# A change to a kernel

A Trainium2 kernel in raw Bass. Each change is traced through the code before it is run; then its result is given, and at the end why.

## The inputs

From the reference program:

~~~python
kernel_name = 'mk_prb_d1_jaxref_r4_92fa31'
~~~

The reference program's inputs, by name, type and shape:

~~~text
L0_attn_x: float32 [2, 1024, 512]
L0_attn_Wq: float32 [512, 512]
L0_attn_Wk: float32 [512, 512]
L0_attn_Wv: float32 [512, 512]
L0_attn_Wo: float32 [512, 512]
L0_ffn_router_weight: float32 [8, 512]
L0_ffn_e_score_correction_bias: float32 [8]
L0_ffn_gate_w: float32 [8, 352, 512]
L0_ffn_up_w: float32 [8, 352, 512]
L0_ffn_down_w: float32 [8, 512, 352]
L0_ffn_shared_gate_w: float32 [704, 512]
L0_ffn_shared_up_w: float32 [704, 512]
L0_ffn_shared_down_w: float32 [512, 704]
~~~

## The kernel

This version passes the check below. Parts that the changes do not touch are left out, as marked.

~~~python
import concourse.bass as bass
from concourse import mybir
from contextlib import ExitStack
F32 = mybir.dt.float32
F32R = mybir.dt.float32r
BF16 = mybir.dt.bfloat16
I32 = mybir.dt.int32
ALU = mybir.AluOpType
ACT = mybir.ActivationFunctionType
AX = mybir.AxisListType
B, S, D = 2, 1024, 512
T = B * S
H, DK = 16, 32
P = 128
NT = T // P
KC = D // P
TBW = 512
NTB = T // TBW
E, F = 8, 352
NSH = 2
NST = (2 * T + E * (P - 1)) // P
NSLOT = NST * P
FCH = [(0, 128), (128, 128), (256, 96)]
NORM_SLOTS, YS = 4, 4
FIRST_AT = [1, 6, 11]
ROW_SLOTS, GS = 8, 4
# ... lines 27 to 29 left out
MASKED = -1e30
def wait(eng, sem, value):
    if not (isinstance(value, int) and value <= 0):
        eng.wait_ge(sem, value)
def pipeline(eng, count, unroll, stages, back=0):
    deepest = max(lag for lag, _ in stages)
    first = max(1, -(-(deepest + back) // unroll))
    last = count // unroll
    def step(i, c):
        for lag, stage in stages:
            turn, at = divmod(c - lag, unroll)
            if isinstance(i, int):
                if 0 <= unroll * (i + turn) + at < count:
                    stage(i + turn, at)
            else:
                stage(i + turn, at)
    for i in range(min(first, last)):
        for c in range(unroll):
            step(i, c)
    if last > first:
        with eng.Fori(first, last) as i:
            for c in range(unroll):
                step(i, c)
    for c in range(count - unroll * last + deepest):
        step(last + c // unroll, c % unroll)
def moe_attention_kernel(nc, x, wqk, wv, wo, router, bias, gate, up, down, sgate, sup, sdown, out):
# ... lines 56 to 59 left out
    xn_dram = nc.dram_tensor("xn_rows", [T + P, D], F32, kind="Internal").ap()
    slots_dram = nc.dram_tensor("slots", [NSLOT, 2], F32, kind="Internal").ap()
    xt_dram = nc.dram_tensor("xt_blocks", [NTB, P, 2, KC, TBW], F32, kind="Internal").ap()
    with ExitStack() as ctx:
        ident = ctx.enter_context(nc.sbuf_tensor("ident", [P, P], F32))
        slot_of = ctx.enter_context(nc.sbuf_tensor("slot_of", [P, NT, 2], I32))
        entry = ctx.enter_context(nc.sbuf_tensor("entry", [P, NT, 2, 2], F32))
# ... lines 67 to 72 stand in the diff
            return [ctx.enter_context(nc.semaphore(f"{name}{k}")) for k in range(n)]
# ... lines 74 to 76 left out
        qk_stored = counters("qk_stored", 2)
        (xt_stored,) = counters("xt_stored", 1)
        y_stored = counters("y_stored", YS)
        rows = ctx.enter_context(nc.sbuf_tensor("rows", [P, ROW_SLOTS], I32))
        rows_ready, experts_ready = counters("routed_input", 2)
# ... lines 82 to 84 left out
        with ExitStack() as shared_ctx:
# ... lines 86 to 89 left out
            chosen, weight, earlier_of = [
                shared_ctx.enter_context(nc.sbuf_tensor(name, [P, NT, E], F32))
                for name in ("chosen", "weight", "earlier_of")]
            count_of = shared_ctx.enter_context(nc.sbuf_tensor("count_of", [P, 1, E], F32))
            with nc.sbuf_tensor("xt_hi", [P, KC, T], F32R) as xt_hi, \
                    nc.sbuf_tensor("xt_lo", [P, KC, T], F32R) as xt_lo:
# ... lines 96 to 100 left out
            attend_phase(nc, x, ident, qk_hi, qk_lo, v_dram, row_dram, xt_dram, shared_w, sgate,
                         sup, sdown, chosen, weight, earlier_of, count_of, slot_of, entry,
                         slot_table, expert_of, slots_dram, out, work, qk_stored, xt_stored)
# ... lines 104 to 112 stand in the diff
    def sbuf(name, shape, dt=F32):
        return ctx.enter_context(nc.sbuf_tensor(name, shape, dt))
    def psum(name, shape):
        return ctx.enter_context(nc.psum_tensor(name, shape, F32))
    def sem(name):
        return ctx.enter_context(nc.semaphore(name))
# ... lines 119 to 124 left out
    at = len(FCH) * e
# ... lines 126 to 128 left out
def norm_phase(nc, x, wv, xt_hi, xt_lo, ident, v_dram, xn_dram, out, work, v_stored,
               xn_stored, zeros_stored, router, r_hi, r_lo, passed):
    with ExitStack() as ctx:
        sbuf, psum, sem = allocator(nc, ctx)
        U = NORM_SLOTS
# ... lines 134 to 145 left out
        r_raw = sbuf("r_raw", [P, KC, E])
# ... lines 147 to 156 left out
        wv_hi_ready = sem("wv_hi_ready")
        wv_lo_ready = sem("wv_lo_ready")
# ... lines 159 to 167 left out
        hi_ready = sem("hi_ready")
# ... lines 169 to 176 stand in the diff
        with nc.Block() as block:
# ... lines 178 to 209 left out
            def _(dve):
# ... lines 211 to 255 left out
                def split_wv(i, c):
                    if isinstance(i, int) and i == 0 and c == 0:
                        dve.wait_ge(wv_hi_ready, 1)
                        nc.vector.tensor_tensor(wv_lo[:, :, :], wv_raw[:, :, :],
                                                wv_hi[:, :, :].bitcast(F32),
                                                ALU.subtract).then_inc(wv_lo_ready, 1)
# ... lines 262 to 270 stand in the diff
                    if isinstance(i, int) and i == 0 and c == 0:
                        act.wait_ge(wv_loaded, 16)
                        nc.scalar.activation(wv_hi[:, :, :], wv_raw[:, :, :],
                                             ACT.Copy).then_inc(wv_hi_ready, 1)
# ... lines 275 to 290 left out
                def v_hi(i, c):
# ... lines 292 to 294 left out
                    nc.scalar.activation(v_stage[:, c, :, 0:DK],
                                         ps_v[c][:, :].rearrange("p (h d) -> p h d", h=H),
# ... lines 297 to 303 stand in the diff
                def transpose(i, c):
# ... lines 305 to 327 left out
def project_phase(nc, wqk, r_hi, r_lo, bias, xt_hi, xt_lo, ident, chosen, weight, earlier_of, count_of,
                  shared_w, sgate, sup, sdown, qk_hi, qk_lo, work, norm_stored, zeros_stored,
                  qk_stored, xt_dram, xt_stored):
    with ExitStack() as ctx:
        sbuf, psum, sem = allocator(nc, ctx)
        U = 2
        CH = 2 * D // P
# ... lines 335 to 343 left out
        sd_raw = sbuf("sd_raw", [P, len(FCH), D])
        bias_b = sbuf("bias_b", [P, 1, E])
        score = sbuf("score", [P, NT, E])
# ... lines 347 to 354 left out
        earlier = sbuf("earlier", [P, P], BF16)
# ... lines 356 to 362 left out
        stored = qk_stored
# ... lines 364 to 372 left out
        q_lo_ready = sem("q_lo_ready")
# ... lines 374 to 383 stand in the diff
            @block.sync
# ... lines 385 to 440 left out
            def _(pe):
# ... lines 442 to 468 left out
                        last.then_inc(q_done, 1)
# ... lines 470 to 476 stand in the diff
                            later = NT - 1 - t
# ... lines 478 to 486 left out
            def _(pool):
                nc.gpsimd.memset(ones[:, :], 1.0).then_inc(ones_ready, 1)
# ... lines 489 to 495 stand in the diff
# ... lines 496 to 524 left out
# ... lines 525 to 541 stand in the diff
                    t = U * i + c
                    wait(dve, w_hi_ready, t + 1)
                    nc.vector.tensor_tensor(w_lo[:, c], w_raw[:, c], w_hi[:, c].bitcast(F32),
                                            ALU.subtract).then_inc(w_lo_ready, 1)
# ... lines 546 to 592 left out
def attend_phase(nc, x, ident, q_hi, q_lo, v_dram, row_dram, xt_dram, shared_w, sgate, sup, sdown,
                 chosen, weight, earlier_of, count_of, slot_of, entry, slot_table, expert_of,
                 slots_dram, out, attended, qk_stored, xt_stored):
    HS = 4
    NB = 12
    HEADS = B * H
    STEPS = HEADS * NB
    QT = S // P
    ROWS = 3 * DK
    VW = 2 * DK + 2
    BLOCKS = [(0, 0), (0, 2), (0, 1), (0, 3),
              (1, 0), (1, 6), (1, 1), (1, 5), (1, 2), (1, 7), (1, 3), (1, 4)]
    PIECES = [(t, k0, min(TBW, P * (t + 1) - k0)) for t, k0 in (
        (6, 0), (5, 0), (6, TBW), (7, 0), (7, TBW), (2, 0), (4, 0), (3, 0), (1, 0), (0, 0),
        (4, TBW), (5, TBW))]
# ... lines 608 to 615 stand in the diff
# ... lines 616 to 618 left out
    DIAGONAL = [n for n, (qb, kt) in enumerate(BLOCKS) if kt >= 4 * qb]
    def span(n):
        qb, kt = BLOCKS[n]
        first = max(0, (kt - 4 * qb) * P)
        return first, TBW - first
    def count(of, s):
        return len(of) * (s // NB) + sum(n <= s % NB for n in of)
    NF = len(FCH)
# ... lines 627 to 631 left out
    def step_cost(s):
# ... lines 633 to 642 stand in the diff
            cost += 270
        return cost
# ... lines 645 to 668 left out
    with ExitStack() as ctx:
        sbuf, psum, sem = allocator(nc, ctx)
        qs = sbuf("qs", [P, HS, S], F32R)
        ks = sbuf("ks", [P, HS, S], F32R)
# ... lines 673 to 681 stand in the diff
        o_copy = sbuf("o_copy", [VW, 2, TBW])
        o_part = sbuf("o_part", [P, 4, DK])
        o_sum = sbuf("o_sum", [P, 4, DK])
        o_inv = sbuf("o_inv", [P, 4, 1])
# ... lines 686 to 691 left out
        hid = sbuf("hid", [P, TBW])
# ... lines 693 to 702 left out
        started = sbuf("started", [P, NST, E])
        slot = sbuf("slot", [P, NT, E])
# ... lines 705 to 711 stand in the diff
        ps_o = psum("ps_o", [P, TBW])
        ps_x = psum("ps_x", [P, TBW])
        ps_ot = ps_x[:, 0:4 * VW].rearrange("p (q w) -> p q w", q=4)
# ... lines 715 to 719 left out
        row_loaded = [sem(f"row_loaded{n}") for n in range(2)]
        consts_ready = sem("consts_ready")
        consts_zeroed = sem("consts_zeroed")
        m_done = sem("m_done")
        m_read = sem("m_read")
        max_ready = sem("max_ready")
# ... lines 726 to 732 left out
# ... lines 733 to 741 stand in the diff
# ... lines 742 to 747 left out
        y_done = sem("y_done")
# ... lines 749 to 755 left out
        d_hi_ready = sem("d_hi_ready")
        d_lo_ready = sem("d_lo_ready")
# ... lines 758 to 767 left out
        with nc.Block() as block:
            @block.sync
            def _(sp):
# ... lines 771 to 776 stand in the diff
                        sp.dma_start(qs[at, c, :].bitcast(F32), q_src[h * DK:(h + 1) * DK, cols]
# ... lines 778 to 805 left out
                def load_gate_up(k):
                    f0, w = FCH[k]
                    wait(sp, gu_lo_ready, 2 * k)
                    for n, src in enumerate((sgate, sup)):
                        sp.dma_start(gu_raw[:, n, :, 0:w], src[1, :, :, f0:f0 + w]
                                     ).then_inc(gu_raw_loaded, 16)
# ... lines 812 to 819 stand in the diff
                    if g == 1:
                        sp.wait_ge(table_padded, 1)
                        sp.dma_start(slots_dram.rearrange("(j p) a -> p j a", p=P),
                                     slot_table[:, :, :]).then_inc(pads_stored, 16)
# ... lines 824 to 840 left out
            def _(pool):
# ... lines 842 to 958 left out
                nc.gpsimd.memset(scratch, 0.0).then_inc(consts_zeroed, 1)
                pool.wait_ge(consts_zeroed, 1)
                nc.gpsimd.affine_select(out=scratch, in_=scratch, compare_op=ALU.is_ge,
                                        fill=MASKED, base=0, pattern=[[1, P]],
                                        channel_multiplier=-1).then_inc(consts_zeroed, 1)
# ... lines 964 to 969 stand in the diff
                    if n in LO_POOL:
                        first, w = span(n)
# ... lines 972 to 987 left out
            def _(act):
# ... lines 989 to 1041 left out
                def split_shared(s):
# ... lines 1043 to 1049 left out
                    for k in DOWN_SPLIT_AT.get(s, ()):
                        f0, w = FCH[k]
                        act.wait_ge(y_done, 4 * (LAST + 1))
                        act.wait_ge(d_raw_loaded, 16 * (k + 1))
# ... lines 1054 to 1060 stand in the diff
                    gate_tanh(s)
# ... lines 1062 to 1064 left out
            def _(dve):
                def maximum(s):
                    g, c = s // NB, s // NB % HS
                    t, k0, w = PIECES[s % NB]
# ... lines 1069 to 1077 stand in the diff
                                                maxima[:, c, QT:QT + 4],
                                                ALU.max).then_inc(max_ready, 1)
                def lo(s):
# ... lines 1081 to 1089 left out
                def normalize(s):
# ... lines 1091 to 1097 left out
                    wait(dve, o_ready, o)
# ... lines 1099 to 1111 stand in the diff
                                            ALU.mult).then_inc(o_ready, 1)
                def gate(s):
# ... lines 1114 to 1143 left out
                def split_shared(s):
# ... lines 1145 to 1151 left out
                    for k in DOWN_SPLIT_AT.get(s - 1, ()):
                        f0, w = FCH[k]
                        dve.wait_ge(d_hi_ready, k + 1)
                        nc.vector.tensor_tensor(sd_lo[0:w, k, :], d_raw[0:w, k, :],
                                                sd_hi[0:w, k, :].bitcast(F32),
                                                ALU.subtract).then_inc(d_lo_ready, 1)
# ... lines 1158 to 1170 stand in the diff
                turned = {"rows": 0, "outputs": 0}
                def maximum(s):
                    g, c = s // NB, s // NB % HS
                    t, k0, w = PIECES[s % NB]
# ... lines 1175 to 1187 stand in the diff
                    g, c = s // NB, s // NB % HS
# ... lines 1189 to 1287 left out
                def shared(s):
                    for f in range(FILLED[s], FILLED[s + 1]):
                        unit, m = divmod(f, PER_UNIT)
                        if m < UP_END[-1]:
# ... lines 1292 to 1304 stand in the diff
              slot_table, rows, rows_ready, xn_dram, gathered, passed, expert_loaded):
    with ExitStack() as ctx:
        sbuf, psum, sem = allocator(nc, ctx)
        U = YS
        R = 2
# ... lines 1310 to 1316 left out
        ps_y = [psum(f"ps_ay{n}", [P, D]) for n in range(R)]
# ... lines 1318 to 1325 left out
        y_done = sem("a_y_done")
        added = sem("a_added")
        with nc.Block() as block:
# ... lines 1329 to 1400 left out
            def _(pe):
# ... lines 1402 to 1409 left out
                def multiply(i, c):
# ... lines 1411 to 1414 left out
                    for k in range(KC):
                        if isinstance(i, int) and i == 0 and c == 0:
                            pe.wait_ge(wo_lo_ready, k + 1)
                        for a, b in ((a_hi, wo_hi), (a_hi, wo_lo), (a_lo, wo_hi)):
                            last = nc.tensor.matmul(ps_y[c % R][:, :], a[:, c % R, k, :], b[:, k, :],
                                                    start=(n == 0), stop=(n == 3 * KC - 1))
# ... lines 1421 to 1427 stand in the diff
        U = ROW_SLOTS
        R = GS
        NF = len(FCH)
        xg = work[:, 0:R, :]
        y = work[:, R:2 * R, :]
        X = 2
# ... lines 1434 to 1443 stand in the diff
        ps_g = [psum(f"ps_rg{n}", [P, TBW]) for n in range(2)]
        ps_u = [psum(f"ps_ru{n}", [P, TBW]) for n in range(2)]
        ps_h = psum("ps_ht", [P, NF, P])
        ps_y = [psum(f"ps_ry{n}", [P, D]) for n in range(2)]
# ... lines 1448 to 1452 left out
        w_used = sem("rw_used")
# ... lines 1454 to 1460 stand in the diff
        def expert(eng, j):
# ... lines 1462 to 1467 stand in the diff
                for e in range(E):
                    sp.wait_ge(expert_loaded[e % len(FIRST_AT)], 64 * (e // len(FIRST_AT) + 1))
                    sp.sem_inc(experts_ready, 1)
# ... lines 1471 to 1474 left out
            def _(pool):
# ... lines 1476 to 1485 left out
                def scatter(i, c):
                    j = U * i + c
                    if isinstance(j, int) and j == 0:
                        for n in range(YS):
                            pool.wait_ge(y_stored[n], 16 * (NT // YS))
                    wait(pool, scattered, 16 * j)
                    wait(pool, y_ready, j + 1)
                    pool.sem_inc(passed, 1)
# ... lines 1494 to 1500 stand in the diff
                def turn_x(i, c):
                    j = U * i + c
                    wait(act, x_turned, j + 1)
                    wait(act, w_used, KC * (j - X + 1))
# ... lines 1505 to 1518 left out
                def gate_unit(i, c):
                    j = U * i + c
                    wait(act, w_used, KC * (j + 1))
# ... lines 1522 to 1529 stand in the diff
# ... lines 1530 to 1536 left out
                def hidden(i, c):
                    j = U * i + c
                    wait(dve, silu_ready, j + 1)
                    wait(dve, h_turned, j - HR + 1)
                    nc.vector.tensor_tensor(hid[:, c % HR, :], ps_u[c % 2][:, 0:F], silu[:, c % HR, :],
# ... lines 1542 to 1552 stand in the diff
                    wait(dve, scattered, 16 * (j - R + 1))
                    nc.vector.tensor_scalar(y[:, c % R, :], ps_y[c % 2][:, :],
# ... lines 1555 to 1561 left out
                def weights_lo(i, c, ks):
                    j = U * i + c
                    e = expert(dve, j)
                    for k in ks:
                        wait(dve, w_hi_ready, KC * j + k + 1)
                        nc.vector.tensor_tensor(w_lo[:, k, :], chunk(e, k),
                                                w_hi[:, k, :].bitcast(F32),
                                                ALU.subtract).then_inc(w_lo_ready, 1)
                def first_chunks(i, c):
# ... lines 1571 to 1578 stand in the diff
                    j = U * i + c
                    wait(pe, gathered[c % R], 16 * (U // R * i + c // R + 1))
# ... lines 1581 to 1585 left out
                def gate_up(i, c):
# ... lines 1587 to 1589 left out
                    for k in range(KC):
                        wait(pe, w_lo_ready, KC * j + k + 1)
                        for n, ps in enumerate((ps_g, ps_u)):
                            for a, b in ((xg_hi, w_hi), (xg_hi, w_lo), (xg_lo, w_hi)):
                                last = nc.tensor.matmul(
                                    ps[c % 2][:, 0:F], a[:, c % X, k, :], b[:, k, n * F:(n + 1) * F],
                                    start=(k == 0 and a is xg_hi and b is w_hi),
                                    stop=(k == KC - 1 and a is xg_lo))
                        last.then_inc(w_used, 1)
# ... lines 1599 to 1620 stand in the diff
# ... lines 1621 to 1659 left out
~~~

## The check

Each version is built for the chip and then run in the instruction-level simulator with its race detector on. The run must end, and the outputs must be finite and agree with the reference within bounds. A version can fail by a data race, a semaphore race, a deadlock, NaN or inf, wrong values, a read of memory that it has not written, or a refusal by the build. The simulator fills memory that was never written with NaN and refuses most reads of bytes that still belong to an earlier tile.

## Change 1, to the kernel above

~~~diff
--- before.py
+++ after.py
@@ -67,6 +67,7 @@
         slot_table = ctx.enter_context(nc.sbuf_tensor("slot_table", [P, NST, 2], F32))
         expert_of = ctx.enter_context(nc.sbuf_tensor("expert_of", [P, NST], I32))
         work = ctx.enter_context(nc.sbuf_tensor("work", [P, NT, D], F32))
+        work_at = nc.sbuf_base - NT * D * 4
         r_hi = ctx.enter_context(nc.sbuf_tensor("r_hi", [P, KC, E], F32R))
         r_lo = ctx.enter_context(nc.sbuf_tensor("r_lo", [P, KC, E], F32R))
         def counters(name, n):
@@ -104,9 +105,10 @@
         with nc.sbuf_tensor("gu_sb", [P, E * KC, 2 * F], F32) as gu_sb, \
                 nc.sbuf_tensor("d_sb", [P, E * len(FCH), D], F32) as d_sb, \
                 nc.sbuf_tensor("y_tile", [P, YS, D], F32) as y_tile:
+            y_at = nc.sbuf_base - YS * D * 4
             out_phase(nc, wo, gate, up, down, ident, work, gu_sb, d_sb, out, y_tile, y_stored,
                       slot_table, rows, rows_ready, xn_dram, gathered, passed, expert_loaded)
-            routed_phase(nc, gate, up, down, ident, gu_sb, d_sb, slot_table, expert_of, xn_dram,
+            routed_phase(nc, work_at, y_at, gate, up, down, ident, gu_sb, d_sb, slot_table, expert_of, xn_dram,
                          work, out, y_stored, rows, rows_ready, gathered, passed, expert_loaded,
                          experts_ready)
 def allocator(nc, ctx):
@@ -169,8 +171,6 @@
         lo_ready = sem("lo_ready")
         v_done = sem("v_done")
         r_loaded = sem("r_loaded")
-        r_hi_ready = sem("r_hi_ready")
-        r_lo_ready = sem("r_lo_ready")
         v_hi_ready = sem("v_hi_ready")
         v_lo_ready = sem("v_lo_ready")
         zeros_ready = sem("zeros_ready")
@@ -262,9 +262,9 @@
                 pipeline(dve, NT, U, [
                     (1, invert), (0, statistics), (1, scale), (2, lo), (0, mean_and_variance),
                     (2, split_wv), (4, v_lo), (0, add_eps), (2, save_lo)], back=U)
-                dve.wait_ge(r_hi_ready, 1)
+                dve.wait_ge(wv_hi_ready, 2)
                 nc.vector.tensor_tensor(r_lo[:, :, :], r_raw[:, :, :], r_hi[:, :, :].bitcast(F32),
-                                        ALU.subtract).then_inc(r_lo_ready, 1)
+                                        ALU.subtract).then_inc(wv_lo_ready, 1)
             @block.scalar
             def _(act):
                 def split_wv(i, c):
@@ -297,7 +297,7 @@
                                          ACT.Copy).then_inc(v_hi_ready, 1)
                 pipeline(act, NT, U, [(0, root), (1, hi), (1, split_wv), (1, save_hi), (3, v_hi)])
                 act.wait_ge(r_loaded, 16)
-                nc.scalar.activation(r_hi[:, :, :], r_raw[:, :, :], ACT.Copy).then_inc(r_hi_ready, 1)
+                nc.scalar.activation(r_hi[:, :, :], r_raw[:, :, :], ACT.Copy).then_inc(wv_hi_ready, 1)
             @block.tensor
             def _(pe):
                 pe.wait_ge(ident_ready, 1)
@@ -374,10 +374,8 @@
         routing = sem("routing")
         weighing = sem("weighing")
         shared_loaded = sem("shared_loaded")
-        shared_hi_ready = sem("shared_hi_ready")
-        shared_lo_ready = sem("shared_lo_ready")
+        shared_split = sem("shared_split")
         ones_ready = sem("ones_ready")
-        earlier_ready = sem("earlier_ready")
         chosen_ready = sem("chosen_ready")
         ranks_done = sem("ranks_done")
         with nc.Block() as block:
@@ -470,7 +468,7 @@
                 def ranks(i, c):
                     if isinstance(i, int) and i == 2 and c == 1:
                         pe.wait_ge(chosen_ready, 1)
-                        pe.wait_ge(earlier_ready, 1)
+                        pe.wait_ge(ones_ready, 2)
                         nc.tensor.matmul(ps_rank[:, :, :], earlier[:, :], chosen_bf[:, :, :], start=True,
                                          stop=False)
                         for t in range(NT - 1):
@@ -489,7 +487,7 @@
                 pool.wait_ge(ones_ready, 1)
                 nc.gpsimd.affine_select(out=earlier[:, :], in_=ones[:, :], compare_op=ALU.is_gt,
                                         fill=0.0, base=0, pattern=[[1, P]],
-                                        channel_multiplier=-1).then_inc(earlier_ready, 1)
+                                        channel_multiplier=-1).then_inc(ones_ready, 1)
                 steps = [0]
                 def then(instruction):
                     steps[0] += 1
@@ -525,17 +523,17 @@
                 pool.wait_ge(shared_loaded, 64)
                 w = FCH[-1][1]
                 for n, (raw, (hi, lo)) in enumerate(zip((sg_raw, su_raw), shared_w)):
-                    nc.gpsimd.tensor_copy(hi[:, :, :], raw[:, :, :]).then_inc(shared_hi_ready, 1)
-                    pool.wait_ge(shared_hi_ready, n + 1)
+                    nc.gpsimd.tensor_copy(hi[:, :, :], raw[:, :, :]).then_inc(shared_split, 1)
+                    pool.wait_ge(shared_split, 2 * n + 1)
                     nc.gpsimd.tensor_tensor(lo[:, :, :], raw[:, :, :], hi[:, :, :].bitcast(F32),
-                                            ALU.subtract).then_inc(shared_lo_ready, 1)
+                                            ALU.subtract).then_inc(shared_split, 1)
                 hi, lo = shared_w[2]
                 for n, part in ((2, (slice(0, P), slice(0, 2))), (3, (slice(0, w), slice(2, 3)))):
                     at = (*part, slice(0, D))
-                    nc.gpsimd.tensor_copy(hi[at], sd_raw[at]).then_inc(shared_hi_ready, 1)
-                    pool.wait_ge(shared_hi_ready, n + 1)
+                    nc.gpsimd.tensor_copy(hi[at], sd_raw[at]).then_inc(shared_split, 1)
+                    pool.wait_ge(shared_split, 2 * n + 1)
                     nc.gpsimd.tensor_tensor(lo[at], sd_raw[at], hi[at].bitcast(F32),
-                                            ALU.subtract).then_inc(shared_lo_ready, 1)
+                                            ALU.subtract).then_inc(shared_split, 1)
             @block.vector
             def _(dve):
                 def split(i, c):
@@ -608,8 +606,8 @@
     AHEAD = 2 * NB
     LO_DVE = [4, 8]
     LO_POOL = [n for n in range(NB) if n not in LO_DVE]
-    EXP, HI, LO, VALUE = AHEAD + 1, AHEAD + 2, AHEAD + 3, AHEAD + 7
-    COPY, TURN, NORM = VALUE, VALUE + 2, VALUE + 3
+    EXP, HI, LO, VALUE = AHEAD, AHEAD + 1, AHEAD + 2, AHEAD + 6
+    COPY, TURN, NORM = VALUE + 1, VALUE + 2, VALUE + 3
     ROW = NB + 2
     DEEPEST = NORM
     ALL = STEPS + DEEPEST + 8
@@ -633,10 +631,10 @@
         cost = 0.0
         if s < STEPS:
             t, k0, w = PIECES[s % NB]
-            cost += w / 2.25 + (40 if k0 + w == P * (t + 1) else 0)
+            cost += w / 2.25
         if 0 <= s - AHEAD < STEPS:
             n = (s - AHEAD) % NB
-            cost += span(n)[1] / 2.25 + (40 if n in DIAGONAL else 0)
+            cost += span(n)[1] / 2.25 + (60 if n in DIAGONAL else 0)
         if 0 <= s - VALUE < STEPS:
             cost += 2 * span((s - VALUE) % NB)[1] / 2.25
         if 0 <= s - TURN < STEPS and (s - TURN) % NB in ENDS:
@@ -673,9 +671,11 @@
         vs = sbuf("vs", [P, HS, QT, VW], F32R)
         late = sbuf("late", [P, P], F32R)
         eye = sbuf("eye", [P, P], F32R)
+        causal = sbuf("causal", [P, TBW])
         maxima = sbuf("maxima", [P, HS, QT + 4])
         row_stage = sbuf("row_stage", [QT, HS, P], F32R)
         NP, NPH, NPL = 4, 6, 5
+        NM = 2
         prob = sbuf("prob", [P, NP, TBW])
         prob_hi = sbuf("prob_hi", [P, NPH, TBW], F32R)
         prob_lo = sbuf("prob_lo", [P, NPL, TBW], F32R)
@@ -705,7 +705,6 @@
         pick = sbuf("pick", [P, NT, E])
         before = sbuf("before", [P, NT, E])
         slot_ab = sbuf("slot_ab", [P, NT, 2])
-        NM = 2
         ps_m = [psum(f"ps_m{n}", [P, TBW]) for n in range(NM)]
         NS = 2
         ps_s = [psum(f"ps_s{n}", [P, TBW]) for n in range(NS)]
@@ -733,9 +732,7 @@
         pv_done = sem("pv_done")
         o_copied = sem("o_copied")
         o_turned = sem("o_turned")
-        part_ready = sem("part_ready")
-        sum_ready = sem("sum_ready")
-        inv_ready = sem("inv_ready")
+        normalizing = sem("normalizing")
         o_ready = sem("o_ready")
         xt_loaded = sem("xt_loaded")
         gate_done = sem("gate_done")
@@ -771,6 +768,10 @@
                 def load_head(g):
                     c, h, b = g % HS, g // B, g % B
                     wait(sp, s_done, NB * (g - HS + 1))
+                    if g % (B * P // DK) == 0:
+                        for chunk in (h * DK // P, (D + h * DK) // P):
+                            n = len(qk_stored)
+                            sp.wait_ge(qk_stored[chunk % n], 32 * (chunk // n + 1))
                     cols = slice(b * S, (b + 1) * S)
                     for n, (q_src, k_src) in enumerate(((q_hi, q_hi), (q_hi, q_lo), (q_lo, q_hi))):
                         at = slice(n * DK, (n + 1) * DK)
@@ -812,8 +813,6 @@
                 def load_shared_down(k):
                     f0, w = FCH[k]
                     sp.dma_start(d_raw[0:w, k, :], sdown[1, f0:f0 + w, :]).then_inc(d_raw_loaded, 16)
-                for stored in qk_stored:
-                    sp.wait_ge(stored, 32 * (2 * D // P // len(qk_stored)))
                 for g in range(HEADS + 4):
                     if g < HEADS:
                         load_head(g)
@@ -964,6 +963,12 @@
                 pool.wait_ge(consts_zeroed, 2)
                 nc.gpsimd.tensor_copy(late[:, :], scratch).then_inc(consts_ready, 1)
                 nc.gpsimd.tensor_copy(eye[:, :], ident[:, :]).then_inc(consts_ready, 1)
+                nc.gpsimd.memset(causal[:, :], 0.0).then_inc(consts_zeroed, 1)
+                pool.wait_ge(consts_zeroed, 3)
+                nc.gpsimd.affine_select(out=causal[:, TBW - P:], in_=causal[:, TBW - P:],
+                                        compare_op=ALU.is_ge, fill=MASKED, base=0,
+                                        pattern=[[-1, P]], channel_multiplier=1
+                                        ).then_inc(consts_ready, 1)
                 placing_steps = place()
                 def lo(s):
                     n = s % NB
@@ -1054,7 +1059,7 @@
                         nc.scalar.activation(sd_hi[0:w, k, :], d_raw[0:w, k, :],
                                              ACT.Copy).then_inc(d_hi_ready, 1)
                 for s in range(ALL):
-                    for lag, stage in ((EXP, exp), (ROW + 1, row), (COPY, copy_o), (HI, hi),
+                    for lag, stage in ((COPY, copy_o), (EXP, exp), (ROW + 1, row), (HI, hi),
                                        (ROW + 6, load_row)):
                         if 0 <= s - lag < STEPS:
                             stage(s - lag)
@@ -1069,9 +1074,15 @@
                     dve.wait_ge(m_done, s + 1)
                     if s % NB == 0:
                         wait(dve, row_turned, g - HS + 1)
-                    at = t if k0 + w == P * (t + 1) else QT + t - 4
-                    nc.vector.reduce_max(maxima[:, c, at:at + 1], ps_m[s % NM][:, 0:w],
-                                         AX.X).then_inc(m_read, 1)
+                    if s == 0:
+                        dve.wait_ge(consts_ready, 5)
+                    if k0 + w == P * (t + 1):
+                        nc.vector.tensor_tensor_reduce(
+                            ps_m[s % NM][:, 0:w], ps_m[s % NM][:, 0:w], causal[:, TBW - w:], 1.0, MASKED,
+                            ALU.add, ALU.max, maxima[:, c, t:t + 1]).then_inc(m_read, 1)
+                    else:
+                        nc.vector.reduce_max(maxima[:, c, QT + t - 4:QT + t - 3],
+                                             ps_m[s % NM][:, 0:w], AX.X).then_inc(m_read, 1)
                     if s % NB == NB - 1:
                         dve.wait_ge(m_read, s + 1)
                         nc.vector.tensor_tensor(maxima[:, c, 4:QT], maxima[:, c, 4:QT],
@@ -1099,13 +1110,12 @@
                     if o == 0:
                         for stored in qk_stored:
                             dve.wait_ge(stored, 32 * (2 * D // P // len(qk_stored)))
-                    nc.vector.reciprocal(o_inv[:, :, :], ps_ot[:, :, 2 * DK:2 * DK + 1]).then_inc(inv_ready, 1)
-                    nc.vector.tensor_copy(o_part[:, :, :], ps_ot[:, :, DK:2 * DK]).then_inc(part_ready, 1)
-                    dve.wait_ge(part_ready, o + 1)
+                    nc.vector.reciprocal(o_inv[:, :, :], ps_ot[:, :, 2 * DK:2 * DK + 1]).then_inc(normalizing, 1)
+                    nc.vector.tensor_copy(o_part[:, :, :], ps_ot[:, :, DK:2 * DK]).then_inc(normalizing, 1)
+                    dve.wait_ge(normalizing, 3 * o + 2)
                     nc.vector.tensor_tensor(o_sum[:, :, :], ps_ot[:, :, 0:DK], o_part[:, :, :],
-                                            ALU.add).then_inc(sum_ready, 1)
-                    dve.wait_ge(inv_ready, o + 1)
-                    dve.wait_ge(sum_ready, o + 1)
+                                            ALU.add).then_inc(normalizing, 1)
+                    dve.wait_ge(normalizing, 3 * o + 3)
                     tiles = slice(b * QT + 4 * half, b * QT + 4 * half + 4)
                     nc.vector.tensor_tensor(attended[:, tiles, h * DK:(h + 1) * DK], o_sum[:, :, :],
                                             o_inv[:, :, :].broadcast_to([P, 4, DK]),
@@ -1158,13 +1168,13 @@
                 nc.vector.memset(ks[ROWS:ROWS + 1, :, :].bitcast(F32), 1.0).then_inc(consts_ready, 1)
                 nc.vector.memset(vs[:, :, :, 2 * DK:].bitcast(F32), 1.0).then_inc(consts_ready, 1)
                 for s in range(ALL):
-                    for lag, stage in ((NORM, normalize), (0, maximum), (LO, lo)):
-                        if 0 <= s - lag < STEPS:
-                            stage(s - lag)
                     gate(s)
                     hidden(s)
                     hidden_lo(s)
                     add(s)
+                    for lag, stage in ((NORM, normalize), (0, maximum), (LO, lo)):
+                        if 0 <= s - lag < STEPS:
+                            stage(s - lag)
                     split_shared(s)
             @block.tensor
             def _(pe):
@@ -1175,13 +1185,9 @@
                     if s % NB == 0:
                         pe.wait_ge(head_loaded[c], 96 * (g // HS + 1))
                     wait(pe, m_read, s - NM + 1)
-                    diagonal = k0 + w == P * (t + 1)
-                    last = nc.tensor.matmul(ps_m[s % NM][:, 0:w], qs[0:ROWS, c, t * P:(t + 1) * P],
-                                            ks[0:ROWS, c, k0:k0 + w], start=True, stop=not diagonal)
-                    if diagonal:
-                        last = nc.tensor.matmul(ps_m[s % NM][:, w - P:w], late[:, :], eye[:, :],
-                                                start=False, stop=True)
-                    last.then_inc(m_done, 1)
+                    nc.tensor.matmul(ps_m[s % NM][:, 0:w], qs[0:ROWS, c, t * P:(t + 1) * P],
+                                     ks[0:ROWS, c, k0:k0 + w], start=True, stop=True
+                                     ).then_inc(m_done, 1)
                 def turn_row(s):
                     if s % NB != 0:
                         return
@@ -1292,13 +1298,13 @@
                             gate_or_up(unit, m)
                         else:
                             down(unit, m - UP_END[-1])
-                pe.wait_ge(consts_ready, 4)
+                pe.wait_ge(consts_ready, 5)
                 for s in range(ALL):
-                    for lag, stage in ((0, maximum), (AHEAD, score)):
+                    for lag, stage in ((AHEAD, score), (VALUE, value)):
                         if 0 <= s - lag < STEPS:
                             stage(s - lag)
                     shared(s)
-                    for lag, stage in ((TURN, turn_o), (VALUE, value), (ROW, turn_row)):
+                    for lag, stage in ((TURN, turn_o), (0, maximum), (ROW, turn_row)):
                         if 0 <= s - lag < STEPS:
                             stage(s - lag)
 def out_phase(nc, wo, gate, up, down, ident, attended, gu_sb, d_sb, out, y_tile, y_stored,
@@ -1421,7 +1427,7 @@
                             n += 1
                     last.then_inc(y_done, 1)
                 pipeline(pe, NT, U, [(0, turn), (1, multiply)])
-def routed_phase(nc, gate, up, down, ident, gu_sb, d_sb, slot_table, expert_of, xn_dram, work, out,
+def routed_phase(nc, work_at, y_at, gate, up, down, ident, gu_sb, d_sb, slot_table, expert_of, xn_dram, work, out,
                  y_stored, rows, rows_ready, gathered, passed, expert_loaded, experts_ready):
     with ExitStack() as ctx:
         sbuf, psum, sem = allocator(nc, ctx)
@@ -1434,10 +1440,17 @@
         xg_hi = sbuf("xg_hi", [P, X, KC, P], F32R)
         xg_lo = sbuf("xg_lo", [P, X, KC, P], F32R)
         HR = 2
-        units = work[:, 3 * R:4 * R, :].rearrange("p a d -> p (a d)")
-        silu, hid = [units[:, n * HR * F:(n + 1) * HR * F].rearrange("p (u f) -> p u f", u=HR)
+        free = work_at + 2 * R * D * 4
+        hid_t_hi, hid_t_lo = [
+            nc.alloc_sbuf_tensor_at(f"hid_t{n}", [P, NF, P], F32R, offset=free + n * NF * P * 4)
+            for n in range(2)]
+        free += 2 * NF * P * 4
+        d_hi = nc.alloc_sbuf_tensor_at("rd_hi", [P, NF, D], F32R, offset=free)
+        d_lo = nc.alloc_sbuf_tensor_at("rd_lo", [P, NF, D], F32R, offset=y_at)
+        free += NF * D * 4
+        silu, hid = [nc.alloc_sbuf_tensor_at(f"units{n}", [P, HR, F], F32, offset=free + n * HR * F * 4)
                      for n in range(2)]
-        hid_t = work[:, 2 * R:2 * R + HR, 0:NF * P].rearrange("p u (k t) -> p u k t", k=NF)
+        assert free + 2 * HR * F * 4 <= work_at + NT * D * 4
         w_hi = sbuf("rw_hi", [P, KC, 2 * F], F32R)
         w_lo = sbuf("rw_lo", [P, KC, 2 * F], F32R)
         ps_t = psum("ps_xt", [P, KC, P])
@@ -1454,7 +1467,12 @@
         silu_ready = sem("rsilu_ready")
         hid_ready = sem("rhid_ready")
         h_turned = sem("h_turned")
-        h_ready = sem("h_ready")
+        h_hi_ready = sem("h_hi_ready")
+        h_lo_ready = sem("h_lo_ready")
+        d_hi_ready = sem("rd_hi_ready")
+        d_lo_ready = sem("rd_lo_ready")
+        d_last_ready = sem("rd_last_ready")
+        d_used = sem("rd_used")
         y_done = sem("ry_done")
         y_ready = sem("y_ready")
         scattered = sem("scattered")
@@ -1462,6 +1480,8 @@
             return eng.value_load(expert_of[0:1, bass.ds(j, 1)], min_val=0, max_val=E - 1)
         def chunk(e, k):
             return gu_sb[:, bass.ds(e * KC + k, 1), :].rearrange("p a f -> p (a f)")
+        def down_chunk(e, k):
+            return d_sb[0:FCH[k][1], bass.ds(e * NF + k, 1), :].rearrange("p a d -> p (a d)")
         with nc.Block() as block:
             @block.sync
             def _(sp):
@@ -1494,7 +1514,15 @@
                     nc.gpsimd.indirect_dma_start(
                         out, bass.IndirectOffsetOnAxis(rows[:, c:c + 1], 0), y[:, c % R, :], None,
                         compute_op=ALU.add).then_inc(scattered, 16)
-                pipeline(pool, NST, U, [(0, gather), (3, scatter)])
+                def down_lo(i, c):
+                    j = U * i + c
+                    e = expert(pool, j)
+                    for k in range(NF - 1):
+                        wait(pool, d_hi_ready, NF * j + k + 1)
+                        nc.gpsimd.tensor_tensor(d_lo[:, k, :], down_chunk(e, k),
+                                                d_hi[:, k, :].bitcast(F32),
+                                                ALU.subtract).then_inc(d_lo_ready, 1)
+                pipeline(pool, NST, U, [(0, gather), (2, down_lo), (3, scatter)])
                 pool.wait_ge(scattered, 16 * NST)
             @block.scalar
             def _(act):
@@ -1522,8 +1550,30 @@
                     wait(act, hid_ready, j - HR + 1)
                     nc.scalar.activation(silu[:, c % HR, :], ps_g[c % 2][:, 0:F], ACT.Silu
                                          ).then_inc(silu_ready, 1)
-                pipeline(act, NST, U, [(0, turn_x), (0, first_chunks), (1, gate_unit), (0, last_chunk)],
-                         back=R)
+                def turn_h(i, c):
+                    j = U * i + c
+                    w = FCH[-1][1]
+                    wait(act, h_turned, j + 1)
+                    wait(act, y_done, j)
+                    nc.scalar.activation(hid_t_hi[:, 0:2, :], ps_h[:, 0:2, :],
+                                         ACT.Copy).then_inc(h_hi_ready, 1)
+                    nc.scalar.activation(hid_t_hi[0:w, 2, :], ps_h[0:w, 2, :],
+                                         ACT.Copy).then_inc(h_hi_ready, 1)
+                def down_hi(i, c):
+                    j = U * i + c
+                    e = expert(act, j)
+                    act.wait_ge(experts_ready, e + 1)
+                    for k, (f0, w) in enumerate(FCH):
+                        if k < NF - 1:
+                            wait(act, d_used, (NF - 1) * (j - 1) + k + 1)
+                        else:
+                            wait(act, y_done, j)
+                        nc.scalar.activation(d_hi[0:w, k, :], down_chunk(e, k),
+                                             ACT.Copy).then_inc(d_hi_ready, 1)
+                for n in range(YS):
+                    act.wait_ge(y_stored[n], 16 * (NT // YS))
+                pipeline(act, NST, U, [(2, turn_h), (2, down_hi), (0, turn_x), (0, first_chunks),
+                                       (1, gate_unit), (0, last_chunk)], back=R)
             @block.vector
             def _(dve):
                 def row_numbers(i, c):
@@ -1542,11 +1592,20 @@
                                             ALU.mult).then_inc(hid_ready, 1)
                 def turn_h(i, c):
                     j = U * i + c
-                    wait(dve, h_turned, j + 1)
-                    wait(dve, y_done, j - HR + 1)
-                    nc.vector.tensor_copy(hid_t[:, c % HR, 0:2, :], ps_h[:, 0:2, :]).then_inc(h_ready, 1)
                     w = FCH[-1][1]
-                    nc.vector.tensor_copy(hid_t[0:w, c % HR, 2, :], ps_h[0:w, 2, :]).then_inc(h_ready, 1)
+                    wait(dve, h_hi_ready, 2 * (j + 1))
+                    for rows_of, ks in ((P, slice(0, 2)), (w, slice(2, 3))):
+                        nc.vector.tensor_tensor(hid_t_lo[0:rows_of, ks, :], ps_h[0:rows_of, ks, :],
+                                                hid_t_hi[0:rows_of, ks, :].bitcast(F32),
+                                                ALU.subtract).then_inc(h_lo_ready, 1)
+                def last_down_lo(i, c):
+                    j = U * i + c
+                    e = expert(dve, j)
+                    w = FCH[-1][1]
+                    wait(dve, d_hi_ready, NF * (j + 1))
+                    nc.vector.tensor_tensor(d_lo[0:w, NF - 1, :], down_chunk(e, NF - 1),
+                                            d_hi[0:w, NF - 1, :].bitcast(F32),
+                                            ALU.subtract).then_inc(d_last_ready, 1)
                 def weigh(i, c):
                     j = U * i + c
                     wait(dve, y_done, j + 1)
@@ -1571,8 +1630,9 @@
                     weights_lo(i, c, range(KC - 1))
                 def last_chunk(i, c):
                     weights_lo(i, c, [KC - 1])
-                pipeline(dve, NST, U, [(0, row_numbers), (4, turn_h), (2, x_lo), (2, first_chunks),
-                                       (3, hidden), (2, last_chunk), (4, weigh)], back=U)
+                pipeline(dve, NST, U, [(0, row_numbers), (4, turn_h), (4, last_down_lo), (2, x_lo),
+                                       (2, first_chunks), (3, hidden), (2, last_chunk),
+                                       (4, weigh)], back=U)
             @block.tensor
             def _(pe):
                 def turn_x(i, c):
@@ -1599,22 +1659,27 @@
                 def turn_h(i, c):
                     j = U * i + c
                     wait(pe, hid_ready, j + 1)
-                    wait(pe, h_ready, 2 * j)
+                    wait(pe, h_lo_ready, 2 * j)
                     for k, (f0, w) in enumerate(FCH):
                         last = nc.tensor.transpose(ps_h[0:w, k, :], hid[:, c % HR, f0:f0 + w], ident[:, :])
                     last.then_inc(h_turned, 1)
                 def down(i, c):
                     j = U * i + c
-                    e = expert(pe, j)
-                    pe.wait_ge(experts_ready, e + 1)
-                    wait(pe, h_ready, 2 * (j + 1))
+                    wait(pe, h_lo_ready, 2 * (j + 1))
                     wait(pe, y_ready, j - 1)
                     for k, (f0, w) in enumerate(FCH):
-                        last = nc.tensor.matmul(
-                            ps_y[c % 2][:, :], hid_t[0:w, c % HR, k, :],
-                            d_sb[0:w, bass.ds(e * NF + k, 1), :].rearrange("p a d -> p (a d)"),
-                            start=(k == 0), stop=(k == NF - 1))
-                    last.then_inc(y_done, 1)
+                        if k < NF - 1:
+                            wait(pe, d_lo_ready, (NF - 1) * j + k + 1)
+                        else:
+                            wait(pe, d_last_ready, j + 1)
+                        for a, b in ((hid_t_hi, d_hi), (hid_t_hi, d_lo), (hid_t_lo, d_hi)):
+                            last = nc.tensor.matmul(ps_y[c % 2][:, :], a[0:w, k, :], b[0:w, k, :],
+                                                    start=(k == 0 and a is hid_t_hi and b is d_hi),
+                                                    stop=(k == NF - 1 and a is hid_t_lo))
+                        if k == NF - 1:
+                            last.then_inc(y_done, 1)
+                        else:
+                            last.then_inc(d_used, 1)
                 pipeline(pe, NST, U, [(2, turn_h), (0, turn_x), (1, gate_up), (2, down)], back=R)
 def kernel(L0_attn_x, L0_attn_Wq, L0_attn_Wk, L0_attn_Wv, L0_attn_Wo, L0_ffn_router_weight,
            L0_ffn_e_score_correction_bias, L0_ffn_gate_w, L0_ffn_up_w, L0_ffn_down_w,
~~~

### Trace

1. The hunks, in the diff's order:
- `work_at`, `y_at`: byte addresses of `work` and `y_tile`, passed to `routed_phase`.
- norm: router split moves onto `wv_hi_ready`, `wv_lo_ready`.
- project: `shared_split` replaces two semaphores; `ones_ready` absorbs `earlier_ready`.
- attend constants: EXP, HI, LO, VALUE one step earlier, COPY still VALUE+1 in absolute terms altered; costs changed.
- `causal` [P,512] added; `NM` moved.
- `normalizing` replaces three semaphores.
- `load_head` waits per chunk instead of for all of `qk_stored`.
- Pool builds `causal`; DVE masks through `tensor_tensor_reduce`; PE drops the mask matmul; stage orders change on ACT, DVE and PE.
- routed: split down weights and split hidden, at fixed addresses, with six semaphores.

2. COPY needs a correction: it was VALUE = AHEAD+7 and is now VALUE+1 = AHEAD+7, so its absolute step is unchanged. VALUE falls from 31 to 30, TURN from 33 to 32, NORM from 34 to 33.

3. Merged semaphores. In norm, ACT's wv copy gives 1 and the router copy gives 2; DVE waits 2. A waiter for 1 can be met only by the first. In project, Pool's n=0 copy gives 1, wait 1, subtract 2; n=1 gives 3, wait 2*1+1=3; n=3 waits 7 after three full pairs. Each threshold needs every earlier increment. `ones_ready`: memset 1, select 2, PE waits 2. `normalizing`: o=0 gives 1 and 2, wait 2, add 3, wait 3; o=63 waits 191 and 192. All producers are one engine, and each threshold equals the full sum issued so far. These close.

4. Can `load_head` read a chunk before it is stored? g=0: chunks 0 and 4, both on `qk_stored[0]`, thresholds 32 and 96. g=8: h=4, chunks 1 and 5, on semaphore 1, 32 and 96. g=24: h=12, chunks 3 and 7, 64 and 128. Eight heads share a chunk (4 h by 2 b), so g%8==0 covers them. The Trainium skill warns that two DMAs in flight on one semaphore can fill each other's count. Whether chunk 6 is issued only after chunk 4 is stored stands in omitted project lines; the two counters for U=2 fit staged reuse, but the lines are not printed. DVE still waits for the totals before its first write to `attended`.

5. Mask direction. Old `scratch[p,j]` keeps j-p>=0, and the product with `eye` transposes it: masked where key exceeds query. New `causal` keeps p-j>=0 with p the query and j the key: the same mask. For piece (6,512,384), `causal[:, 128:]` is 384 wide and its last 128 columns hold the triangle. For (0,0,128) it is `causal[:, 384:]`. Non-diagonal (5,0,512) writes column QT+1, as before.

6. Legality of the reduce: one input in PSUM, one in SBUF, fp32 output to PSUM in place. The skill allows VectorE one PSUM tensor input and 4-byte writes. Bank overlap with PE: PE's maximum(s) waits `m_read` s-1, counted after the DVE instruction of s-2, so the same bank is free. DVE waits `m_done` s+1.

7. `consts_ready`: Pool late, eye, causal give 3; DVE memsets give 2; PE and DVE wait 5. `consts_zeroed`: memset, select, memset reach 3 before the causal select. Before the loop DVE issues its memsets first, so waiting for 5 cannot block them. Pool's select in place follows the wait for 3.

8. Attend rotation. hi(s) at step s+25 reuses slot s%6, freed by value(s-6) at step s+24. lo(s) at s+26 needs value(s-5) at s+25. A new query block's value at step T needs the copy of the previous block; ACT does that copy first in step T, needing PE value of step T-1. Exp at step T needs score, first on PE. Turn at +32 follows copy at +31, normalize at +33. Ends fall at steps 11 and 7 modulo 12 for turning, normalizing at 0 and 8, while the row turn is at 2. DVE now serves shared gating before its maximum, and PE serves shared before its maximum, which keeps the same relative order. Remaining shared waits are omitted.

9. Routed addresses. Base is 8*512*4=16384 into `work`. hid_t pair: 3072, to 19456. d_hi: 6144, to 25600. silu and hid: 5632, to 31232, below 32768. d_lo 6144 fits in y_tile's 8192. xg and y stay in the first 16384. No overlap.

10. Does d_lo overwrite y_tile while output DMAs read it? ACT waits all `y_stored` at 64 before its first `down_hi`; Pool and DVE wait `d_hi_ready`, so they follow.

11. Reuse of d_hi. For j=1, chunk 0 waits `d_used` 1, chunk 1 waits 2, chunk 2 waits `y_done` 1. PE reached each only after `d_lo_ready` or `d_last_ready`, so Pool and DVE have finished reading too. For j=8: 15, 16 and 8. Pool waits 3j+k+1, DVE 3(j+1). Rows of chunk 2 are 0:96 for every writer and reader. hid_t_hi waits `y_done` j, and hid_t_lo follows through `h_hi_ready`.

12. `ps_h`: ACT reads after `h_turned`, DVE after both ACT copies, PE rewrites after `h_lo_ready` 2j. One bank, never two engines at once. Products hi·hi, hi·lo, lo·hi start only at k=0 and stop only at the last.

13. Cycle among engines? For unit m, ACT cycle m+2 opens with turn_h(m), needing PE turn_h(m), needing DVE hidden(m) in DVE cycle m+3. That DVE cycle first needs ACT's down_hi(m-1), turn_x(m+1) and first_chunks(m+1), all ACT cycle m+1. Down_hi(m-1) needs down(m-2), PE cycle m, fed by DVE cycle m+2, itself fed by ACT cycle m. Weigh(m) needs down(m), before which PE gate_up(m+1) needs DVE cycle m+3. Pool down_lo(m) follows gather(m+2) and precedes scatter(m). Every edge points back; the drain keeps these lags. `experts_ready`, dropped by PE, is now awaited by ACT, and the others inherit it.

14. Weighing: no fault follows from printed lines. The riskiest access is d_lo over y_tile, closed by ACT's `act.wait_ge(y_stored[n], 16 * (NT // YS))`. Residual doubt lies in the 2 KiB for `causal`, the fixed-address allocation and the omitted store ordering. The forecast is a pass.

Verdict before the run: it passes the check (chance of passing: 77 in 100).

### Result

The version passed the check. It also gave the right result on a Trainium2 chip.

## Why change 1 passed

A near version failed with a data race:

~~~text
PsumBankConflict: PSUM bank conflict (core 0): DVE READ(ps_ht) and the earlier Activation READ(ps_ht) both use PSUM bank 5, partitions 0-31, and nothing orders them: the earlier instruction is Activation instruction #1129 and engine DVE is only synchronized with Activation instructions through #1128.
Prior Instruction I-15050 : ACT Activation out=[dt.float32r@hid_t0_13799_set+256:[[384, 96], [1, 128]]] in=[dt.float32@ps_ht_set+256:[[384, 96], [1, 128]], 0, 1, 0] func=ActivationFunctionType.Copy  update:S[h_hi_ready]++1
[cut]
~~~

From that version to this one (the hunks that bear on the fault; 13 others are left out):

~~~diff
--- before.py
+++ after.py
@@ -1602,6 +1594,6 @@
                     j = U * i + c
                     w = FCH[-1][1]
-                    for n, (rows_of, ks) in enumerate(((P, slice(0, 2)), (w, slice(2, 3)))):
-                        wait(dve, h_hi_ready, 2 * j + n + 1)
+                    wait(dve, h_hi_ready, 2 * (j + 1))
+                    for rows_of, ks in ((P, slice(0, 2)), (w, slice(2, 3))):
                         nc.vector.tensor_tensor(hid_t_lo[0:rows_of, ks, :], ps_h[0:rows_of, ks, :],
                                                 hid_t_hi[0:rows_of, ks, :].bitcast(F32),
~~~

The easiest place to break is `ps_h`: [P, 3, 128] in F32 is 1536 bytes a partition, so all three chunks share one bank. ACT reads it in two copies, each adding 1 to `h_hi_ready`, and DVE then reads the same bank for `hid_t_lo`. `wait(dve, h_hi_ready, 2 * (j + 1))` holds DVE until both copies are complete.

The near version waited `2 * j + n + 1`. For j = 0, n = 0 that is 1: only the copy of chunks 0:2 is done. The data of the first subtract is ready, but ACT may still be reading chunk 2 in the bank. The message names this: prior instruction I-15050 (#1129) reads `ps_ht_set+256` on 96 partitions, the chunk-2 copy, while DVE is synchronized through #1128.

The rule is in the PSUM skill page and the message: two engines may not access one bank and 32-partition quadrant together, reads against reads and disjoint columns included. The 13 other differing hunks are not printed; the note above the diff gives the printed one as the one that bears on the fault.

PE refills `ps_h` only after `h_lo_ready` reaches 2j, so it stays off the bank too. The passing version ran correctly on a chip; the near version on a chip is not run.

The trace in hindsight. Step 12 decided it: "DVE after both ACT copies" and "One bank, never two engines at once" name the very order that the near version lacked. Step 1's muddled COPY clause is put right by step 2 (31 before and after). Recounted and holding: 96 and 128 for the `qk_stored` thresholds, 191 and 192 for `normalizing`, 31232 bytes below 32768 in `work`, 6144 within 8192 in `y_tile`.

Step 4 left chunk 6 against chunk 4 to omitted store lines, and step 8 left the shared waits to omitted ones. The pass settles, for the simulator, both of these, the space for `causal` and the fixed-address allocation. Step 14 ranked `d_lo` over `y_tile` as riskiest, while the near version failed at `ps_h`.

To carry over. When a conversion out of PSUM is split between ScalarE and VectorE, check each wait against every access of the other engine to that bank and quadrant, not only against the columns whose data is needed.
